# A change to a kernel

A Trainium2 kernel in Tile. Each change is traced through the code before it is run; then its result is given, and at the end why.

## The inputs

From the reference program:

~~~python
kernel_name = 'mk_gnn_resnorm_d1_gnn_r8_a28e6c'
def setup_inputs(seed: int=0):
    np.random.seed(seed)
    _w = jnp.asarray
    def _rec_inputs():
        import jax
        import jax.numpy as jnp
        _gk = jax.random.key(seed)
        x = -0.0005121 + 1.001 * jax.random.normal(jax.random.fold_in(_gk, 1), (6250, 64), jnp.float32)
        src = jax.random.randint(jax.random.fold_in(_gk, 2), (200000,), 0, 6250, jnp.int32)
        dst = jax.random.randint(jax.random.fold_in(_gk, 3), (200000,), 0, 6250, jnp.int32)
        _o = jnp.argsort(dst, stable=True)
        src = src[_o]
        dst = dst[_o]
        edge_attr_32 = 0.000196303 + 1.00016 * jax.random.normal(jax.random.fold_in(_gk, 11), (200000, 32), jnp.float32)
        edge_attr_9 = 1.05584e-05 + 1.00008 * jax.random.normal(jax.random.fold_in(_gk, 12), (200000, 9), jnp.float32)
        node_vec = 0.00452826 + 1.00397 * jax.random.normal(jax.random.fold_in(_gk, 14), (6250,), jnp.float32)
        return (x, src, dst, edge_attr_32, edge_attr_9, node_vec)
    x, src, dst, edge_attr_32, edge_attr_9, node_vec = _rec_inputs()
    def _L0_gnn_setup():
        import jax, jax.numpy as jnp
        import numpy as np
        N = 6250
        E = 100000
        F = 64
        M = 9
        D = 32
        H = 64
        AVG_DEG = E / N
        key = jax.random.key(seed)
        ks = jax.random.split(key, 14)
        features = jax.random.normal(ks[0], (N, F), jnp.float32)
        edge_index = jax.random.randint(ks[1], (2, E), 0, N)
        edge_attr = jax.random.normal(ks[2], (E, D), jnp.float32)
        edge_sh = jax.random.normal(ks[3], (E, M), jnp.float32)
        c_noise = jax.random.normal(ks[4], (N,), jnp.float32)
        W1 = jax.random.normal(ks[5], (D, H), jnp.float32) / np.sqrt(D)
        b1 = jnp.zeros((H,), jnp.float32)
        W2 = jax.random.normal(ks[6], (H, M), jnp.float32) / np.sqrt(H)
        b2 = jnp.zeros((M,), jnp.float32)
        W_tp = jax.random.normal(ks[7], (F, M, F), jnp.float32) / np.sqrt(F * M)
        Wn1 = jax.random.normal(ks[8], (1, H), jnp.float32)
        bn1 = jnp.zeros((H,), jnp.float32)
        Wn2 = jax.random.normal(ks[9], (H, 2 * F), jnp.float32) / np.sqrt(H)
        bn2 = jnp.zeros((2 * F,), jnp.float32)
        return dict(features=features, edge_index=edge_index, edge_attr=edge_attr, edge_sh=edge_sh, c_noise=c_noise, W1=W1, b1=b1, W2=W2, b2=b2, W_tp=W_tp, Wn1=Wn1, bn1=bn1, Wn2=Wn2, bn2=bn2)
    _L0_gnn_all = _L0_gnn_setup()
    _L0_gnn_in = {k: v for k, v in _L0_gnn_all.items() if k in ('W1', 'b1', 'W2', 'b2', 'W_tp', 'Wn1', 'bn1', 'Wn2', 'bn2')}
    del _L0_gnn_all
    return {'x': x, 'src': src, 'dst': dst, 'edge_attr_32': edge_attr_32, 'edge_attr_9': edge_attr_9, 'node_vec': node_vec, 'L0_gnn_W1': _L0_gnn_in['W1'], 'L0_gnn_b1': _L0_gnn_in['b1'], 'L0_gnn_W2': _L0_gnn_in['W2'], 'L0_gnn_b2': _L0_gnn_in['b2'], 'L0_gnn_W_tp': _L0_gnn_in['W_tp'], 'L0_gnn_Wn1': _L0_gnn_in['Wn1'], 'L0_gnn_bn1': _L0_gnn_in['bn1'], 'L0_gnn_Wn2': _L0_gnn_in['Wn2'], 'L0_gnn_bn2': _L0_gnn_in['bn2']}
~~~

## The kernel

This version passes the check below.

~~~python
from contextlib import ExitStack
import concourse.bass as bass
import concourse.tile as tile
from concourse import mybir
from concourse._compat import with_exitstack
F32 = mybir.dt.float32
I32 = mybir.dt.int32
F16 = mybir.dt.float16
F32R = mybir.dt.float32r
AF = mybir.ActivationFunctionType
ALU = mybir.AluOpType
AX = mybir.AxisListType
P = 128
N, F, M, D, H, E = 6250, 64, 9, 32, 64, 200000
NJ = 49
NPAD = P * NJ
NT = (E + P - 1) // P
KB = 16
NBLK = (NT + KB - 1) // KB
W = 8
WM = W * M
ZT = 8
FB = 2
AHEAD = 6
LB = 2
Q = 4
J = 7
SPG = range(7, NBLK, 6)
SPR = 22
EPS = 1e-5
KH = 8
NROW = NPAD + P
NACC = 4
def rows(ap, n):
    return bass.AP(tensor=ap.tensor, offset=ap.offset, ap=[[0, n]] + [list(s) for s in ap.ap])
def pair(q):
    return [g for g in (2 * q - 1, 2 * q) if 0 <= g < NBLK]
def picked(g):
    return Q - (3 * g % 8 < 3)
def tiles(g):
    return min(KB, NT - g * KB)
@with_exitstack
def gnn_resnorm_kernel(ctx: ExitStack, tc: tile.TileContext, x, src, dst, dst_row, ea, sh, cn,
                       w1, b1, w2, b2, wtp, wn1, bn1, wn2, bn2, out):
    nc = tc.nc
    consts = ctx.enter_context(tc.tile_pool(name="consts", bufs=1))
    dram = ctx.enter_context(tc.tile_pool(name="dram", bufs=1, space=bass.MemoryType.DRAM))
    src_i = consts.tile([P, NBLK * KB], I32)
    dst_i = consts.tile([P, NBLK * KB], I32)
    w1bd = consts.tile([P, 2 * H], F32)
    b1c = consts.tile([P, 1], F32)
    w2bd = consts.tile([P, 2, M], F32)
    b2r = consts.tile([P, M], F32)
    wtc2 = consts.tile([P, 5, F], F32)
    flag_i = consts.tile([1, 1], I32)
    gam = consts.tile([P, NJ, F], F32)
    xb = consts.tile([P, NJ, F], F32)
    eps = consts.tile([P, 1], F32)
    with ExitStack() as fast:
        loads = fast.enter_context(tc.tile_pool(name="loads", bufs=3))
        work = fast.enter_context(tc.tile_pool(name="work", bufs=2))
        gath = fast.enter_context(tc.tile_pool(name="gath", bufs=AHEAD + 1))
        keep = fast.enter_context(tc.tile_pool(name="keep", bufs=1))
        psum = fast.enter_context(tc.tile_pool(name="psum", bufs=1, space=bass.MemoryType.PSUM))
        late = fast.enter_context(tc.tile_pool(name="late", bufs=2))
        hs, hs_dma = {}, {}
        def gather(g):
            hs[g] = gath.tile([P, KB, F], F32, tag="hs", name=f"hs{g}")
            hs_dma[g] = [nc.gpsimd.indirect_dma_start(
                out=hs[g][:, t - g * KB, :], out_offset=None, in_=x,
                in_offset=bass.IndirectOffsetOnAxis(ap=src_i[:, t:t + 1], axis=0))
                for t in range(g * KB + (g in SPG), g * KB + tiles(g) - picked(g))]
        src_r = keep.tile([len(SPG), P], I32)
        def load_rows(g, e0):
            for e in range(e0, min(e0 + SPR, P), 8):
                n = min(8, min(e0 + SPR, P) - e)
                _, vs = nc.values_load_multi_w_load_instructions(
                    src_r[SPG.index(g):SPG.index(g) + 1, e:e + n], engines=[mybir.EngineType.SP],
                    min_val=0, max_val=NPAD - 1,
                    skip_runtime_bounds_check_because="src is below N, as for the gathers")
                for k in range(n):
                    nc.sync.dma_start(hs[g][e + k:e + k + 1, 0, :], x[bass.ds(vs[k], 1), :])
        ident = keep.tile([P, P], F32)
        ident2 = keep.tile([P, F], F32)
        w2p = keep.tile([P, D], F32)
        b2c = keep.tile([P, 1], F32)
        xs = [keep.tile([P, J, F, J], F32R, name=f"xs{i}") for i in range(2)]
        wi = keep.tile([P, W], F32)
        nf = keep.tile([P, 2 * P], F32)
        lo = keep.tile([P, NBLK], F32)
        nk = keep.tile([P, J], F32)
        li = keep.tile([P, J], F32)
        zt = keep.tile([P, 4, 5, KB, W], F32)
        rel = keep.tile([P, NBLK * KB], F32)
        nid = keep.tile([P, NBLK], F32)
        first_f = keep.tile([KB, NBLK], F32)
        bad = keep.tile([P, 4], F32)
        ext = keep.tile([P, 4], F32)
        C = NBLK * Q
        jl = keep.tile([P, C], F32)
        kd = dram.tile([C, P], F16, name="kd")
        cn_d = dram.tile([P, NJ], F32, name="cn_d")
        cn_v = cn_d.rearrange("p j -> (p j)")
        wn1c = keep.tile([H, 1], F32)
        bn1c = keep.tile([H, 1], F32)
        wn2a = keep.tile([H + 1, 2 * F], F32)
        ht = [keep.tile([H + 1, 4, P], F32, name=f"ht{k}") for k in range(2)]
        def setup(temp):
            for t in (w1bd, w2bd, w2p, b2c):
                nc.vector.memset(t, 0.0)
            nc.sync.dma_start(src_i[:, 0:AHEAD * KB], src[:, 0:AHEAD * KB])
            for q in range(4):
                nc.sync.dma_start(w1bd[q * D:(q + 1) * D, (q % 2) * H:(q % 2 + 1) * H], w1)
            nc.sync.dma_start(src_i[:, AHEAD * KB:], src[:, AHEAD * KB:])
            xb_r = xb.rearrange("p j f -> p (j f)")
            row_i = xb_r[0:1, 0:NBLK * KB].bitcast(I32)
            nc.scalar.dma_start(row_i, dst[0:1, :])
            first_i = temp.tile([NBLK, KB], I32)
            nc.scalar.dma_start(first_i, dst[0].rearrange("(g k) -> g k", k=KB))
            cn_j = temp.tile([NJ, P], F32)
            nc.scalar.dma_start(cn_j, cn)
            for s in range(2):
                nc.scalar.dma_start(b1c[s * H:(s + 1) * H, :], b1.unsqueeze(1))
            xk = gam.rearrange("p (h l) f -> p h (l f)", h=J)
            x_v = x.rearrange("(p h l) f -> p h (l f)", h=J, l=J)
            for h0, h1 in ((0, 2), (2, 4), (4, 7)):
                nc.scalar.dma_start(xk[:, h0:h1, :], x_v[:, h0:h1, :])
            load(0)
            for s in range(2):
                nc.sync.dma_start(w2p[s * H:(s + 1) * H, s * M:(s + 1) * M], w2)
            nc.sync.dma_start(dst_i, dst)
            lo_i = temp.tile([P, NBLK], I32)
            nc.gpsimd.iota(lo_i, pattern=[[P, NBLK // 2], [P, 2]], base=-P, channel_multiplier=0)
            n_i = temp.tile([P, 2 * P], I32)
            nc.gpsimd.iota(n_i, pattern=[[1, 2 * P]], base=0, channel_multiplier=0)
            sel_i = temp.tile([KB, P], I32)
            nc.gpsimd.iota(sel_i, pattern=[[1, P]], base=0, channel_multiplier=-W)
            p_i = temp.tile([P, 1], I32)
            nc.gpsimd.iota(p_i, pattern=[[1, 1]], base=0, channel_multiplier=1)
            nk_i = temp.tile([P, J], I32)
            nc.gpsimd.iota(nk_i, pattern=[[P, J]], base=0, channel_multiplier=1)
            for g in range(AHEAD):
                gather(g)
            one = temp.tile([1, 1], F32)
            nc.vector.memset(one, 0.0)
            one_o = temp.tile([1, 1], F32)
            nc.scalar.activation(one_o, one, AF.Silu)
            row_f = xb_r[0:1, NBLK * KB:2 * NBLK * KB]
            nc.scalar.copy(row_f, row_i)
            first_t = temp.tile([NBLK, KB], F32)
            nc.scalar.copy(first_t, first_i)
            nc.vector.tensor_copy(nf, n_i)
            pf = temp.tile([P, 1], F32)
            nc.vector.tensor_copy(pf, p_i)
            nc.vector.tensor_scalar(ident, nf[:, 0:P], pf, None, op0=ALU.is_equal)
            nc.vector.tensor_add(ident2, ident[:, 0:F], ident[:, F:P])
            zero = temp.tile([P, 1], F32)
            nc.vector.memset(zero, 0.0)
            for k in range(2):
                nc.vector.memset(ht[k][H:H + 1], 1.0)
            nc.vector.memset(wtc2[F:P, 4], 0.0)
            ones1 = temp.tile([1, P], F32)
            nc.vector.memset(ones1, 1.0)
            nc.vector.memset(eps, EPS)
            nc.vector.tensor_copy(nk, nk_i)
            nc.vector.tensor_copy(wi, n_i[:, 0:W])
            nc.vector.tensor_copy(li, n_i[:, 0:J])
            zt_r = zt.rearrange("p a c k w -> p (a c k w)")
            s_f, kp, kh, rest, t0, t1 = [zt_r[:, k * C:(k + 1) * C] for k in range(6)]
            ti = [t.bitcast(I32) for t in (t0, t1)]
            s_f = s_f.rearrange("p (g k) -> p g k", k=Q)
            nc.vector.tensor_copy(s_f[:, 0:NBLK - 1, :],
                                  src_i.rearrange("p (g k) -> p g k", k=KB)[:, 0:NBLK - 1, KB - Q:])
            nc.vector.tensor_copy(s_f[:, NBLK - 1, :], src_i[:, NT - Q:NT])
            s_f = s_f.rearrange("p g k -> p (g k)")
            nc.vector.tensor_scalar(ti[0], s_f, 2675.0, None, op0=ALU.mult)
            nc.vector.tensor_scalar(ti[0], ti[0], 17, None, op0=ALU.logical_shift_right)
            nc.vector.tensor_copy(kp, ti[0])
            nc.vector.scalar_tensor_tensor(rest, kp, -float(J * J), s_f, op0=ALU.mult, op1=ALU.add)
            nc.vector.tensor_scalar(ti[1], rest, 37.0, None, op0=ALU.mult)
            nc.vector.tensor_scalar(ti[1], ti[1], 8, None, op0=ALU.logical_shift_right)
            nc.vector.tensor_scalar(kh, ti[1], float(P), None, op0=ALU.mult)
            kf = s_f
            nc.vector.tensor_add(kf, kp, kh)
            for c0 in range(0, C, P):
                n = min(P, C - c0)
                p_kt = psum.tile([P, P], F32, tag=("s", "r")[c0 // P % 2], name=f"p_kt{c0}")
                nc.tensor.transpose(p_kt[0:n], kf[:, c0:c0 + n], ident)
                kt = t1[:, c0 // 2:c0 // 2 + P // 2].bitcast(F16)
                nc.scalar.copy(kt[0:n], p_kt[0:n])
                nc.sync.dma_start(kd[c0:c0 + n, :], kt[0:n])
            nc.vector.scalar_tensor_tensor(jl, kh, -float(J) / P, rest, op0=ALU.mult, op1=ALU.add)
            hidden(0, act=False)
            load_keys(0)
            load_keys(LB)
            for c in range(KB // 4):
                for s in range(2):
                    q = c * D + s * M
                    nc.sync.dma_start(b2c[q:q + M, :], b2.unsqueeze(1))
            rel_v = rel.rearrange("p (a b c) -> p a b c", a=2, b=2)
            dst_v = dst_i.rearrange("p (a b c) -> p a b c", a=2, b=2)
            row_v = row_f.rearrange("p (a b c) -> p a b c", a=2, b=2)
            def base(a_):
                p_b = psum.tile([P, 2, KB * P // 4], F32, tag="p1", name=f"p_b{a_}")
                for b_ in range(2):
                    nc.tensor.matmul(p_b[:, b_, 0:NBLK * KB // 4], ones1, row_v[:, a_, b_, :], start=True, stop=True)
                nc.vector.tensor_sub(rel_v[:, a_], dst_v[:, a_], p_b[:, :, 0:NBLK * KB // 4])
            nc.vector.tensor_copy(lo, lo_i)
            sel_a = temp.tile([KB, P], F32)
            nc.vector.tensor_scalar(sel_a, sel_i, -0.5, None, op0=ALU.is_gt)
            sel = temp.tile([KB, P], F32)
            nc.vector.scalar_tensor_tensor(sel, sel_i, W - 0.5, sel_a, op0=ALU.is_lt, op1=ALU.mult)
            pw_i = temp.tile([P, 1], I32)
            nc.vector.tensor_scalar(pw_i, p_i, W - 1, None, op0=ALU.bitwise_and)
            pw = temp.tile([P, 1], F32)
            nc.vector.tensor_copy(pw, pw_i)
            def ids():
                p_nid = psum.tile([P, NBLK], F32, tag="s", name="p_nid")
                nc.tensor.matmul(p_nid, sel, first_f, start=True, stop=True)
                nc.vector.scalar_tensor_tensor(nid, p_nid, pw, lo, op0=ALU.add, op1=ALU.subtract)
            def between(h):
                if h == 0:
                    p_f = psum.tile([KB, NBLK], F32, tag="s", name="p_f")
                    nc.tensor.matmul(p_f, first_t, ident[0:NBLK, 0:NBLK], start=True, stop=True)
                    nc.scalar.copy(first_f, p_f)
                elif h == 1:
                    keys(0)
                    hots(0, 0, Q)
                elif h == 3:
                    p_cn = psum.tile([P, NJ], F32, tag="s", name="p_cn")
                    nc.tensor.matmul(p_cn, cn_j, ident[0:NJ, 0:NJ], start=True, stop=True)
                    cn_s = temp.tile([P, NJ], F32)
                    nc.scalar.copy(cn_s, p_cn)
                    nc.sync.dma_start(cn_d, cn_s)
                    nc.sync.dma_start(wn1c, wn1.rearrange("o h -> h o"))
                    nc.sync.dma_start(bn1c, bn1.unsqueeze(1))
                    gate_load(0)
                    nc.sync.dma_start(wn2a[0:H, :], wn2)
                    nc.sync.dma_start(wn2a[H:H + 1, :], bn2.unsqueeze(0))
                    for q in range(2):
                        n = (M + 1 - q) // 2
                        nc.sync.dma_start(wtc2[q * F:(q + 1) * F, 0:n, :], wtp[:, q:M:2, :])
                    load(LB)
                    with nc.allow_non_contiguous_dma(reason="2048 words, once"):
                        nc.sync.dma_start(src_r, src[:, SPG[0] * KB:NBLK * KB:6 * KB].rearrange("p g -> g p"))
            for h in range(J):
                xh = gam[:, h * J:(h + 1) * J, :].rearrange("p l f -> p f l")
                xp = psum.tile([P, F, J], F32, tag="px" if h in (2, 3) else "pz", name=f"x{h}", bufs=2)
                nc.scalar.copy(xp, xh)
                nc.scalar.copy(xs[0][:, h], xh)
                nc.vector.tensor_sub(xs[1][:, h], xp, xs[0][:, h].bitcast(F32))
                if h == 1:
                    hidden_act(0)
                between(h)
            pick(0, 0)
            keys(1)
            hots(1, 0, Q)
            base(0)
            near(0)
            second(0)
            pick(0, 1)
            base(1)
            nc.vector.memset(rel[:, NT:], 0.0)
            if E % P:
                nc.vector.memset(rel[E % P:, NT - 1:NT], 0.0)
            for f in weights(0):
                f()
            ids()
            hidden(1)
            nc.scalar.copy(zt[F:P, :, 4].rearrange("p a k w -> p a (k w)"),
                           zero[F:P, :, None].to_broadcast([F, 4, P]))
            for t in range(2, Q):
                pick(0, t)
            nc.sync.dma_start(xb, x.rearrange("(j p) f -> p j f", p=P))
            for s in range(2):
                nc.sync.dma_start(w2bd[s * H:(s + 1) * H, s, :], w2)
            nc.sync.dma_start(b2r, rows(b2, P))
        def reach(k):
            if k < 2:
                nc.vector.tensor_reduce(ext[:, k:k + 1], rel, AX.X, (ALU.max, ALU.min)[k])
                return
            at = late.tile([KB, NBLK], F32, tag="at", name="at", bufs=1)
            nc.vector.tensor_sub(at, first_f, lo[0:KB])
            nc.vector.memset(bad, 0.0)
            for i, op in enumerate((ALU.max, ALU.min)):
                nc.vector.tensor_reduce(ext[0:KB, 2 + i:3 + i], at, AX.X, op)
            for i, (n, lim, op) in enumerate(((P, W - 0.5, ALU.is_gt), (P, -0.5, ALU.is_lt),
                                              (KB, 2 * P - W + 0.5, ALU.is_gt), (KB, -0.5, ALU.is_lt))):
                nc.vector.tensor_scalar(bad[0:n, i:i + 1], ext[0:n, i:i + 1], lim, None, op0=op)
            p_bad = psum.tile([1, 4], F32, tag="s", name="p_bad")
            nc.tensor.matmul(p_bad, nf[:, 1:2], bad, start=True, stop=True)
            n_bad = late.tile([1, 1], F32, tag="nb", name="n_bad", bufs=1)
            nc.vector.tensor_reduce(n_bad, p_bad, AX.X, ALU.add)
            nc.vector.tensor_copy(flag_i, n_bad)
        cb = {}
        def gate_load(j0):
            nj = min(4, NJ - j0)
            cb[j0] = loads.tile([H, 4, P], F32, tag="cb", name=f"cb{j0}", bufs=2)
            nc.sync.dma_start(cb[j0][:, :nj].rearrange("h j p -> h (j p)"), rows(cn_v[j0 * P:(j0 + nj) * P], H))
        def gate_hidden(j0):
            nj = min(4, NJ - j0)
            nc.scalar.activation(ht[j0 // 4 % 2][0:H, :nj], cb.pop(j0)[:, :nj], AF.Silu, bias=bn1c, scale=wn1c)
        def gate(j, pe):
            nc.vector.tensor_scalar(gam[:, j, :], pe[:, 0:F], 1.0, 0.25, op0=ALU.add, op1=ALU.mult)
            nc.vector.tensor_add(xb[:, j, :], xb[:, j, :], pe[:, F:2 * F])
        out_v = out.rearrange("(j p) f -> p j f", p=P)
        def finish(j0, j1, sums):
            y = late.tile([P, j1 - j0, F], F32, tag="y", name=f"y{j0}")
            finish_nodes(nc, late, eps, sums, y, gam[:, j0:j1, :], xb[:, j0:j1, :], out_v[:, j0:j1, :], j0)
        ea_t, sh_t, oh_t, kr_t, st, a, zs = {}, {}, {}, {}, {}, {}, {}
        def load(g):
            n = min(LB, NBLK - g)
            e = loads.tile([P, LB, KB * P // 4], F32, tag="ea", name=f"ea{g}")
            nc.sync.dma_start(e[:, :n, :], ea[g:g + n].rearrange("g p c -> p g c"))
            s = loads.tile([P, LB, KB, M], F32, tag="sh", name=f"sh{g}")
            nc.sync.dma_start(s[:, :n].rearrange("p g k m -> p g (k m)"), sh[g:g + n].rearrange("g p c -> p g c"))
            for i in range(n):
                ea_t[g + i] = e[:, i, :]
                sh_t[g + i] = s[:, i]
        def near(g):
            n = min(LB, NBLK - g)
            o = loads.tile([P, LB * KB, W], F32, tag="oh", name=f"oh{g}")
            nc.vector.tensor_tensor(
                o[:, :n * KB, :], rel[:, g * KB:(g + n) * KB].unsqueeze(2).to_broadcast([P, n * KB, W]),
                wi[:, None, :].to_broadcast([P, n * KB, W]), op=ALU.is_equal)
            for i in range(n):
                oh_t[g + i] = o[:, i * KB:(i + 1) * KB, :]
        def load_keys(g):
            n = min(LB, NBLK - g)
            kr = loads.tile([P, LB, Q, P], F16, tag="kr", name=f"kr{g}", bufs=2)
            nc.sync.dma_start(kr[:, 0:n].rearrange("p g t e -> p (g t e)"),
                              rows(kd[g * Q:(g + n) * Q, :].rearrange("c e -> (c e)"), P))
            for i in range(n):
                kr_t[g + i] = kr[:, i, Q - picked(g + i):, :]
        p1_t = {}
        def hidden(g, act=True):
            e = ea_t.pop(g)
            p1 = psum.tile([P, 2, KB * P // 4], F32, tag="p1", name=f"p1_{g}")
            for i in range(2):
                nc.tensor.matmul(p1[:, i, :], w1bd[i * 64:(i + 1) * 64, :], e[i * 64:(i + 1) * 64, :],
                                 start=True, stop=True)
            p1_t[g] = p1
            if act:
                hidden_act(g)
        def hidden_act(g):
            st[g] = work.tile([P, 2, KB * P // 4], F32, tag="st", name=f"st{g}")
            nc.scalar.activation(st[g], p1_t.pop(g), AF.Silu, bias=b1c)
        p2, p2s = {}, {}
        def second(g):
            s = st.pop(g)
            p2[g] = psum.tile([P, 2, 2 * P], F32, tag="s", name=f"p2_{g}")
            for c in range(KB // 4):
                nc.tensor.matmul(p2[g][c * D:(c + 1) * D, 0, :].rearrange("p (i e) -> p i e", i=2), w2p,
                                 s[:, :, c * P:(c + 1) * P], start=True, stop=True)
            p2s[g] = work.tile([P, 2 * P], F32, tag="p2s", name=f"p2s{g}")
            nc.scalar.activation(p2s[g], p2[g][:, 0, :], AF.Identity, bias=b2c)
        def weights(g):
            p, v = p2.pop(g), p2s.pop(g)
            def part(i):
                nc.tensor.transpose(p[:, 1, i * P:(i + 1) * P], v[:, i * P:(i + 1) * P], ident)
                if i == 0:
                    return
                sw = p[:, 0, 0:KB * M].rearrange("p (t m) -> p t m", m=M)
                sh = sh_t.pop(g)
                for i in range(2):
                    nc.vector.tensor_mul(
                        sw[:, 8 * i:8 * i + 8].rearrange("p (s c) m -> p s c m", s=2),
                        p[:, 1, i * P:(i + 1) * P].rearrange("p (c q) -> p c q", q=D)[:, :, 0:2 * M]
                        .rearrange("p c (s m) -> p s c m", s=2),
                        sh[:, 8 * i:8 * i + 8].rearrange("p (s c) m -> p s c m", s=2))
                a[g] = work.tile([P, KB, M, W], F32, tag="a", name=f"a{g}")
                nc.vector.tensor_mul(a[g], oh_t.pop(g)[:, :, None, :].to_broadcast([P, KB, M, W]),
                                     sw.unsqueeze(3).to_broadcast([P, KB, M, W]))
            return [lambda i=i: part(i) for i in range(2)]
        hot_k = {}
        pk_t = {}
        def keys(g):
            pk_t[g] = psum.tile([P, Q, P], F32, tag="r", name=f"pk{g}")
            nc.scalar.copy(pk_t[g][:, 0:picked(g), :], kr_t.pop(g))
        def hots(g, t0, t1):
            for t in range(t0, min(t1, picked(g))):
                hot_k[g, t] = late.tile([P, J, P], F32R, tag="hot_k", name=f"hot_k{g}_{t}", bufs=7)
                nc.vector.tensor_tensor(hot_k[g, t], pk_t[g][:, t, None, :].to_broadcast([P, J, P]),
                                        nk.unsqueeze(2).to_broadcast([P, J, P]), op=ALU.is_equal)
        def pick(g, t, other=()):
            other = [f for fs in other for f in fs]
            q = picked(g) if g < NBLK else 0
            if t >= q:
                for f in other:
                    f()
                return
            px = psum.tile([P, F, J], F32, tag="px", name=f"px{g}_{t}", bufs=2)
            for h in range(J):
                for i in range(2):
                    nc.tensor.matmul(px.rearrange("p f l -> p (f l)"), hot_k[g, t][:, h, :],
                                     xs[i][:, h].rearrange("p f l -> p (f l)"),
                                     start=(h == 0 and i == 0), stop=(h == J - 1 and i == 1))
                    if i == 1 and other:
                        other.pop(0)()
            for f in other:
                f()
            xm = late.tile([P, F, J], F32, tag="xm", name=f"xm{g}_{t}")
            c = (g + 1) * Q - q + t
            nc.vector.scalar_tensor_tensor(xm, li[:, None, :].to_broadcast([P, F, J]), jl[:, c:c + 1], px,
                                           op0=ALU.is_equal, op1=ALU.mult)
            nc.vector.tensor_reduce(hs[g][:, tiles(g) - q + t, :], xm, AX.X, ALU.add)
        def sums(g):
            z = zs[g] = zt[:, g % 4]
            if tiles(g) < KB:
                nc.vector.memset(z[:, :, tiles(g):, :], 0.0)
            return z
        def windows(g):
            nk = tiles(g)
            hsg, ag = hs.pop(g), a.pop(g)
            z = zs[g] if g in zs else sums(g)
            for k0 in range(0, nk, ZT):
                n = min(ZT, nk - k0)
                pz = psum.tile([P, ZT // 2, M, W], F32, tag="pz", name=f"pz{g}_{k0}", bufs=2)
                for k in range(n):
                    v = k % 2
                    mm = nc.tensor.matmul(pz[v * F:(v + 1) * F, k // 2].rearrange("p m w -> p (m w)"),
                                          hsg[:, k0 + k, :], ag[:, k0 + k].rearrange("p m w -> p (m w)"),
                                          start=True, stop=True)
                    if k0 + k == 0:
                        for d in hs_dma.pop(g)[(g not in SPG):]:
                            tc.add_manual_dep(mm.ins, d.ins.name, mybir.DependencyInfo(
                                mybir.DependencyClass.Sync, mybir.DependencyReason.DATA), reason="rows of the group")
                for v in range(2):
                    for h in range(2):
                        nc.scalar.copy(
                            z[h * F:(h + 1) * F, 0:5 - h, k0 + v:k0 + n:2, :].rearrange("p m k w -> p k m w"),
                            pz[v * F:(v + 1) * F, 0:(n + 1 - v) // 2, h:M:2, :])
        r, hot, carry, yt = {}, {}, {}, {}
        def halves(q, pr):
            n = len(pair(q))
            r[q] = work.tile([P, 2, 2, F], F32R, tag="r", name=f"r{q}")
            nc.scalar.copy(r[q][:, 0:n, 0], pr)
            nc.vector.tensor_sub(r[q][:, 0:n, 1], pr, r[q][:, 0:n, 0].bitcast(F32))
            for g in pair(q):
                hot[g] = work.tile([P, 2 * P], F32R, tag="c", name=f"c{g}")
                nc.vector.tensor_scalar(hot[g], nf, nid[:, g:g + 1], None, op0=ALU.is_equal)
        def project(q):
            gs = pair(q)
            pt = psum.tile([P, 2, 4 * P], F32, tag="p1", name=f"pt{q}")
            z = [zs.pop(g).rearrange("p c k w -> p c (k w)") for g in gs]
            if len(gs) == 1:
                for c in range(5):
                    nc.tensor.matmul(pt[:, 0, 0:F], z[0][:, c], wtc2[:, c, :], start=(c == 0), stop=(c == 4))
                halves(q, pt[:, 0, 0:F].unsqueeze(1))
                return []
            for c in range(5):
                for h in range(2):
                    nc.tensor.matmul(pt[h * F:(h + 1) * F, 0, 0:P], wtc2[:, c, :], z[h][:, c],
                                     start=(c == 0), stop=(c == 4))
            rt = work.tile([P, P], F32, tag="rt", name=f"rt{q}")
            nc.scalar.copy(rt, pt[:, 0, 0:P])
            def turn():
                nc.tensor.transpose(pt[:, 1, 0:P], rt, ident)
                halves(q, pt[:, 1, 0:P].rearrange("p (g f) -> p g f", g=2))
            return [lambda: None, lambda: None, turn]
        def place(q, pd):
            gs = pair(q)
            def part(k):
                nc.tensor.matmul(pd, r[q][:, k].rearrange("p s f -> p (s f)"), hot.pop(gs[k]),
                                 start=(k == 0), stop=(k == len(gs) - 1))
                if k == len(gs) - 1:
                    r.pop(q)
                    if q < NJ:
                        carry[q] = work.tile([P, P], F32, tag="carry", name=f"carry{q}")
                        nc.scalar.copy(carry[q], pd[:, P:2 * P])
                    if q > 0:
                        yt[q - 1] = work.tile([P, P], F32, tag="yt", name=f"yt{q}", bufs=3)
                        nc.vector.tensor_add(yt[q - 1], pd[:, 0:P], carry.pop(q - 1))
            return [lambda k=k: part(k) for k in range(len(gs))]
        def bring(j0, j1, py):
            def part(j):
                nc.tensor.matmul(py[:, j - j0], yt.pop(j), ident2, start=True, stop=True)
                if j == j1 - 1:
                    finish(j0, j1, py[:, 0:j1 - j0])
            return [lambda j=j: part(j) for j in range(j0, j1)]
        def nodes(i):
            ps = psum.tile([P, 4, P], F32, tag="s", name=f"ps{i}")
            parts = []
            if 0 <= i - 2 < NJ:
                def product(j=i - 2):
                    nc.tensor.matmul(ps[:, 2], ht[j // 4 % 2][:, j % 4], wn2a, start=True, stop=True)
                parts.append(product)
            if i % 2 == 0 and i >= 2:
                parts += place(i // 2 - 1, ps[:, 0:2].rearrange("p a n -> p (a n)"))
            j = (i - 5) // 2
            if i % 2 == 1 and i >= 5 and j % FB == FB - 1:
                parts += bring(j + 1 - FB, j + 1, ps[:, 3].rearrange("p (j f) -> p j f", f=F))
            if 0 <= i - 2 < NJ:
                parts.append(lambda: gate(i - 2, ps[:, 2]))
            return parts
        with tc.manual_schedule(), tc.tile_pool(name="temp", bufs=1) as temp:
            setup(temp)
            for i in range(NBLK):
                if i + AHEAD < NBLK:
                    gather(i + AHEAD)
                if i % LB == 0 and i + LB < NBLK:
                    if i > 0:
                        load(i + LB)
                    near(i + LB)
                if i % LB == 1 and i + 1 + LB < NBLK:
                    load_keys(i + 1 + LB)
                if i % 4 == 3 and i + 1 < NJ:
                    gate_load(i + 1)
                for g in SPG:
                    if 0 < g - i <= AHEAD:
                        load_rows(g, (AHEAD - g + i) * SPR)
                more = []
                if i + 2 < NBLK:
                    keys(i + 2)
                    more = [lambda: hots(i + 2, 0, 2)]
                pick(i + 1, 0, [nodes(i), more])
                if i + 2 < NBLK:
                    hots(i + 2, 2, Q)
                if 3 <= i <= 5:
                    reach(i - 3)
                if i + 2 < NBLK:
                    hidden(i + 2)
                if i + 1 < NBLK:
                    second(i + 1)
                if i < NBLK - 2:
                    windows(i)
                turn = project(i // 2) if i % 2 == 1 else []
                if i % 4 == 1 and i - 1 < NJ:
                    gate_hidden(i - 1)
                if i + 1 < NBLK:
                    pick(i + 1, 1, [weights(i + 1), turn])
                for t in range(2, Q):
                    pick(i + 1, t)
                if i == NBLK - 1:
                    for f in turn:
                        f()
                    ps = psum.tile([P, 4, P], F32, tag="s", name="ps_l")
                    for f in place(i // 2, ps[:, 0:2].rearrange("p a n -> p (a n)")):
                        f()
                    py = psum.tile([P, FB, F], F32, tag="r", name="py_l")
                    for f in bring(NJ - 3, NJ - 1, py):
                        f()
                if i >= NBLK - 2:
                    windows(i)
                if i == NBLK - 2:
                    sums(i + 1)
            project(NBLK // 2)
            ps = psum.tile([P, 4, P], F32, tag="s", name="ps_n")
            for f in place(NBLK // 2, ps[:, 0:2].rearrange("p a n -> p (a n)")):
                f()
            for f in bring(NJ - 1, NJ, psum.tile([P, 1, F], F32, tag="r", name="py_n")):
                f()
    bad_n = nc.values_load(flag_i[0:1, 0:1], min_val=0, max_val=4 * P,
                           skip_runtime_bounds_check_because="a count of at most 4 P")
    with tc.If(bad_n > 0):
        general_path(tc, dram, x, dst_row, ea, sh, src_i, dst_i, w1bd, b1c, w2bd, b2r, wtc2,
                     gam, xb, eps, out)
def finish_nodes(nc, work, eps, sums, y, gam, xb, out, tag):
    n = y.shape[1]
    nc.vector.tensor_mul(y, sums, gam)
    nc.vector.tensor_add(y, y, xb)
    mean = work.tile([P, n], F32, tag="mean", name=f"mean{tag}")
    nc.vector.tensor_reduce(mean, y, AX.X, ALU.add)
    nc.vector.tensor_scalar(mean, mean, 1.0 / F, None, op0=ALU.mult)
    nc.vector.tensor_sub(y, y, mean.unsqueeze(2).to_broadcast([P, n, F]))
    sq = work.tile([P, n, F], F32, tag="sq", name=f"sq{tag}")
    nc.vector.tensor_mul(sq, y, y)
    var = work.tile([P, n], F32, tag="var", name=f"var{tag}")
    nc.vector.tensor_reduce(var, sq, AX.X, ALU.add)
    nc.scalar.activation(var, var, AF.Sqrt, bias=eps, scale=1.0 / F)
    nc.vector.reciprocal(var, var)
    o = work.tile([P, n, F], F32, tag="o", name=f"o{tag}")
    nc.vector.tensor_mul(o, y, var.unsqueeze(2).to_broadcast([P, n, F]))
    nc.sync.dma_start(out, o)
def general_path(tc, dram, x, dst_row, ea, sh, src_i, dst_i, w1bd, b1c, w2bd, b2r, wtc,
                 gam, xb, eps, out):
    nc = tc.nc
    with ExitStack() as ctx:
        loads = ctx.enter_context(tc.tile_pool(name="g_loads", bufs=2))
        work = ctx.enter_context(tc.tile_pool(name="g_work", bufs=1))
        keep = ctx.enter_context(tc.tile_pool(name="g_keep", bufs=1))
        psum = ctx.enter_context(tc.tile_pool(name="g_psum", bufs=1, space=bass.MemoryType.PSUM))
        jp = keep.tile([P, P], I32)
        nc.gpsimd.iota(jp, pattern=[[1, P]], base=0, channel_multiplier=-1)
        before = keep.tile([P, P], F32)
        nc.vector.tensor_scalar(before, jp, 0.0, None, op0=ALU.is_lt)
        spare_i = keep.tile([P, 1], I32)
        nc.gpsimd.iota(spare_i, pattern=[[1, 1]], base=NPAD, channel_multiplier=1)
        spare = keep.tile([P, 1], F32)
        nc.vector.tensor_copy(spare, spare_i)
        dst_f = keep.tile([P, NBLK * KB], F32)
        nc.vector.tensor_copy(dst_f, dst_i)
        to_spare = keep.tile([P, NBLK * KB], F32)
        nc.vector.tensor_scalar(to_spare, dst_f, -1.0, spare, op0=ALU.mult, op1=ALU.add)
        zero = work.tile([P, NROW * F // P], F32, tag="outer", name="zero")
        nc.vector.memset(zero, 0.0)
        acc = []
        for r in range(NACC):
            a = dram.tile([NROW, F], F32, name=f"acc{r}")
            nc.scalar.dma_start(a.rearrange("(p j) f -> p (j f)", p=P), zero)
            acc.append(a)
        for b in range(NBLK):
            c0 = b * KB
            nk = min(KB, NT - c0)
            ea_t = loads.tile([P, KB * P // 4], F32, tag="ea", name=f"g_ea{b}")
            nc.sync.dma_start(ea_t, ea[b])
            sh_t = loads.tile([P, KB, M], F32, tag="sh", name=f"g_sh{b}")
            nc.sync.dma_start(sh_t, sh[b].rearrange("p (k m) -> p k m", m=M))
            db = loads.tile([P, KB, P], I32, tag="db", name=f"g_db{b}", bufs=1)
            nc.sync.dma_start(db.rearrange("p k e -> p (k e)"), rows(dst_row[b], P))
            st = []
            for i in range(2):
                p1 = psum.tile([P, KB * P // 4], F32, tag="mlp1", name=f"g_p1_{b}_{i}")
                nc.tensor.matmul(p1, w1bd[i * 64:(i + 1) * 64, :], ea_t[i * 64:(i + 1) * 64, :],
                                 start=True, stop=True)
                s = work.tile([P, KB * P // 4], F32, tag=f"st{i}", name=f"g_st{b}_{i}")
                nc.scalar.activation(s, p1, AF.Silu, bias=b1c)
                st.append(s)
            p2 = psum.tile([P, KB, M], F32, tag="mlp2", name=f"g_p2_{b}")
            for i in range(2):
                for c in range(KB // 4):
                    nc.tensor.matmul(p2.rearrange("p (i s c) m -> p i s c m", i=2, s=2)[:, i, :, c, :],
                                     st[i][:, c * P:(c + 1) * P], w2bd,
                                     start=True, stop=True)
            sw = work.tile([P, KB, M], F32, tag="sw", name=f"g_sw{b}")
            nc.vector.tensor_add(sw, p2, b2r[:, None, :].to_broadcast([P, KB, M]))
            nc.vector.tensor_mul(sw, sw, sh_t)
            same = work.tile([P, KB, P], F32, tag="same", name=f"g_same{b}")
            nc.vector.tensor_tensor(same, db, dst_i[:, c0:c0 + KB].unsqueeze(2).to_broadcast([P, KB, P]),
                                    op=ALU.is_equal)
            earlier = work.tile([P, KB, P], F32, tag="earlier", name=f"g_earlier{b}")
            nc.vector.tensor_mul(earlier, same, before[:, None, :].to_broadcast([P, KB, P]))
            cnt = work.tile([P, KB], F32, tag="cnt", name=f"g_cnt{b}")
            nc.vector.tensor_reduce(cnt, earlier, AX.X, ALU.max)
            off = work.tile([P, KB], F32, tag="off", name=f"g_off{b}")
            nc.vector.tensor_mul(off, cnt, to_spare[:, c0:c0 + KB])
            row = work.tile([P, KB], I32, tag="row", name=f"g_row{b}", bufs=2)
            nc.vector.tensor_add(row, off, dst_f[:, c0:c0 + KB])
            for h0 in range(0, nk, KH):
                i = (c0 + h0) // KH
                kh = min(KH, nk - h0)
                hsi = loads.tile([P, KH, F], F32, tag="hs", name=f"g_hs{i}")
                for k in range(kh):
                    t = c0 + h0 + k
                    nc.gpsimd.indirect_dma_start(
                        out=hsi[:, k, :], out_offset=None, in_=x,
                        in_offset=bass.IndirectOffsetOnAxis(ap=src_i[:, t:t + 1], axis=0))
                u = work.tile([P, KH, M, F], F32, tag="outer", name=f"g_u{i}")
                for k in range(0, kh, 4):
                    n = min(4, kh - k)
                    nc.vector.tensor_mul(
                        u[:, k:k + n],
                        hsi[:, k:k + n, None, :].to_broadcast([P, n, M, F]),
                        sw[:, h0 + k:h0 + k + n, :].unsqueeze(3).to_broadcast([P, n, M, F]))
                pm = psum.tile([P, KH, F], F32, tag="pm", name=f"g_pm{i}", bufs=2)
                for k in range(kh):
                    pz = psum.tile([P, 8, P], F32, tag="pz", name=f"g_pz{i}_{k}", bufs=2)
                    for c in range(4):
                        nc.tensor.matmul(pz[:, c, :], u[:, k, 2 * c:2 * c + 2, :], same[:, h0 + k, :],
                                         start=True, stop=True)
                    nc.tensor.matmul(pz[0:F, 4, :], u[:, k, M - 1, :], same[:, h0 + k, :],
                                     start=True, stop=True)
                    z = work.tile([P, 5, P], F32, tag="z", name=f"g_z{i}_{k}", bufs=2)
                    nc.scalar.copy(z[:, 0:4, :], pz[:, 0:4, :])
                    nc.vector.tensor_copy(z[0:F, 4, :], pz[0:F, 4, :])
                    for c in range(4):
                        nc.tensor.matmul(pm[:, k, :], z[:, c, :], wtc[:, c, :], start=(c == 0), stop=False)
                    nc.tensor.matmul(pm[:, k, :], z[0:F, 4, :], wtc[0:F, 4, :], start=False, stop=True)
                msg = work.tile([P, KH, F], F32, tag="msg", name=f"g_msg{i}", bufs=2)
                nc.scalar.copy(msg[:, :kh, :], pm[:, :kh, :])
                for k in range(kh):
                    nc.gpsimd.indirect_dma_start(
                        out=acc[k % NACC], in_=msg[:, k, :], in_offset=None,
                        out_offset=bass.IndirectOffsetOnAxis(ap=row[:, h0 + k:h0 + k + 1], axis=0),
                        compute_op=ALU.add)
        JC = 7
        out_v = out.rearrange("(j p) f -> p j f", p=P)
        acc_v = [a[0:NPAD, :].rearrange("(j p) f -> p j f", p=P) for a in acc]
        for j0 in range(0, NJ, JC):
            js = slice(j0, j0 + JC)
            a = [work.tile([P, JC, F], F32, tag=f"a{r}", name=f"g_a{r}_{j0}") for r in range(NACC)]
            for r in range(NACC):
                (nc.sync if r % 2 == 0 else nc.scalar).dma_start(a[r], acc_v[r][:, js, :])
            nc.vector.tensor_add(a[0], a[0], a[1])
            nc.vector.tensor_add(a[2], a[2], a[3])
            nc.vector.tensor_add(a[0], a[0], a[2])
            finish_nodes(nc, work, eps, a[0], a[0], gam[:, js, :], xb[:, js, :], out_v[:, js, :], f"g{j0}")
_INS = ['x', 'src', 'dst', 'dst_row', 'ea', 'sh', 'cn', 'w1', 'b1', 'w2', 'b2', 'wtp',
        'wn1', 'bn1', 'wn2', 'bn2']
def kernel(x, src, dst, edge_attr_32, edge_attr_9, node_vec, L0_gnn_W1, L0_gnn_b1, L0_gnn_W2,
           L0_gnn_b2, L0_gnn_W_tp, L0_gnn_Wn1, L0_gnn_bn1, L0_gnn_Wn2, L0_gnn_bn2):
    import numpy as np
    import concourse.bacc as bacc
    from concourse.bass_utils import run_bass_kernel_spmd as run
    def padded(a, n, fill=0):
        a = np.asarray(a)
        p = np.full((n,) + a.shape[1:], fill, a.dtype)
        p[:a.shape[0]] = a
        return p
    ne = NBLK * KB * P
    dst_p = padded(dst, ne, N)
    lay = {
        'x': padded(x, NPAD),
        'src': padded(src, ne).reshape(-1, P).T,
        'dst': dst_p.reshape(-1, P).T,
        'dst_row': dst_p.reshape(NBLK, KB * P),
        'ea': padded(edge_attr_32, ne).reshape(NBLK, 4, KB * P // 4, D).transpose(0, 1, 3, 2)
              .reshape(NBLK, 4 * D, KB * P // 4),
        'sh': padded(edge_attr_9, ne).reshape(NBLK, KB, P, M).transpose(0, 2, 1, 3)
              .reshape(NBLK, P, KB * M),
        'cn': padded(node_vec, NPAD).reshape(P, NJ).T,
        'w1': L0_gnn_W1, 'b1': L0_gnn_b1, 'w2': L0_gnn_W2, 'b2': L0_gnn_b2, 'wtp': L0_gnn_W_tp,
        'wn1': L0_gnn_Wn1, 'bn1': L0_gnn_bn1, 'wn2': L0_gnn_Wn2, 'bn2': L0_gnn_bn2,
    }
    nc = bacc.Bacc("TRN2", target_bir_lowering=False, num_devices=1)
    arrays, args = {}, []
    for name in _INS:
        a = np.ascontiguousarray(lay[name])
        arrays[f"in_{name}_dram"] = a
        args.append(nc.dram_tensor(f"in_{name}_dram", a.shape, mybir.dt.from_np(a.dtype),
                                   kind="ExternalInput").ap())
    args.append(nc.dram_tensor("out_dram", (NPAD, F), F32, kind="ExternalOutput").ap())
    with tile.TileContext(nc) as tc:
        gnn_resnorm_kernel(tc, *args)
    r = run(nc, [arrays], core_ids=[0])
    return r.results[0]["out_dram"][:N]
~~~

## The check

Each version is built for the chip and then run in the instruction-level simulator with its race detector on. The run must end, and the outputs must be finite and agree with the reference within bounds. A version can fail by a data race, a semaphore race, a deadlock, NaN or inf, wrong values, a read of memory that it has not written, or a refusal by the build. The simulator fills memory that was never written with NaN and refuses most reads of bytes that still belong to an earlier tile. Tile gives a tile its slot at its first write; tiles of one tag take their slots in the order in which the code first writes them, while other ready work may be reordered; a deadlock over slots is found when the kernel is built. The race detector takes semaphore waits and drains, with what follows from them, as order. Queue order serves between TensorE's matmuls and transposes, except in the row-tile case below; on another engine it does not order a compute instruction's write after an earlier compute instruction's read, whatever the distance. It also counts as data races, when nothing orders them, two engines on one PSUM bank and 32-partition quadrant, reads included; two matmuls from different row tiles of one tiling mode into one bank and quadrant; and two Pool instructions in which different Q7 cores both read or both write the same 16 partitions, the cores being counted from each operand's start partition. A wait on an engine's compute instruction covers its earlier compute instructions. Most reads of SBUF or PSUM bytes last written under another tensor's name are refused, padding included.

## Change 1, to the kernel above

~~~diff
--- before.py
+++ after.py
@@ -25,8 +25,8 @@
 LB = 2
 Q = 4
 J = 7
-SPG = range(7, NBLK, 6)
-SPR = 22
+SPG = range(7, NBLK, 5)
+SPR = 26
 EPS = 1e-5
 KH = 8
 NROW = NPAD + P
@@ -72,8 +72,8 @@
                 for t in range(g * KB + (g in SPG), g * KB + tiles(g) - picked(g))]
         src_r = keep.tile([len(SPG), P], I32)
         def load_rows(g, e0):
-            for e in range(e0, min(e0 + SPR, P), 8):
-                n = min(8, min(e0 + SPR, P) - e)
+            for e in range(e0, min(e0 + SPR, P), SPR // 2):
+                n = min(SPR // 2, min(e0 + SPR, P) - e)
                 _, vs = nc.values_load_multi_w_load_instructions(
                     src_r[SPG.index(g):SPG.index(g) + 1, e:e + n], engines=[mybir.EngineType.SP],
                     min_val=0, max_val=NPAD - 1,
@@ -242,7 +242,7 @@
                         nc.sync.dma_start(wtc2[q * F:(q + 1) * F, 0:n, :], wtp[:, q:M:2, :])
                     load(LB)
                     with nc.allow_non_contiguous_dma(reason="2048 words, once"):
-                        nc.sync.dma_start(src_r, src[:, SPG[0] * KB:NBLK * KB:6 * KB].rearrange("p g -> g p"))
+                        nc.sync.dma_start(src_r, src[:, SPG[0] * KB:NBLK * KB:5 * KB].rearrange("p g -> g p"))
             for h in range(J):
                 xh = gam[:, h * J:(h + 1) * J, :].rearrange("p l f -> p f l")
                 xp = psum.tile([P, F, J], F32, tag="px" if h in (2, 3) else "pz", name=f"x{h}", bufs=2)
@@ -304,9 +304,11 @@
             nc.vector.tensor_scalar(gam[:, j, :], pe[:, 0:F], 1.0, 0.25, op0=ALU.add, op1=ALU.mult)
             nc.vector.tensor_add(xb[:, j, :], xb[:, j, :], pe[:, F:2 * F])
         out_v = out.rearrange("(j p) f -> p j f", p=P)
+        stores = []
         def finish(j0, j1, sums):
             y = late.tile([P, j1 - j0, F], F32, tag="y", name=f"y{j0}")
-            finish_nodes(nc, late, eps, sums, y, gam[:, j0:j1, :], xb[:, j0:j1, :], out_v[:, j0:j1, :], j0)
+            o = finish_nodes(nc, late, eps, sums, y, gam[:, j0:j1, :], xb[:, j0:j1, :], j0)
+            stores.append(lambda: nc.sync.dma_start(out_v[:, j0:j1, :], o))
         ea_t, sh_t, oh_t, kr_t, st, a, zs = {}, {}, {}, {}, {}, {}, {}
         def load(g):
             n = min(LB, NBLK - g)
@@ -413,7 +415,7 @@
             nk = tiles(g)
             hsg, ag = hs.pop(g), a.pop(g)
             z = zs[g] if g in zs else sums(g)
-            for k0 in range(0, nk, ZT):
+            for k0 in reversed(range(0, nk, ZT)) if nk < KB else range(0, nk, ZT):
                 n = min(ZT, nk - k0)
                 pz = psum.tile([P, ZT // 2, M, W], F32, tag="pz", name=f"pz{g}_{k0}", bufs=2)
                 for k in range(n):
@@ -427,7 +429,7 @@
                                 mybir.DependencyClass.Sync, mybir.DependencyReason.DATA), reason="rows of the group")
                 for v in range(2):
                     for h in range(2):
-                        nc.scalar.copy(
+                        (nc.vector.tensor_copy if v and g >= NBLK - 2 else nc.scalar.copy)(
                             z[h * F:(h + 1) * F, 0:5 - h, k0 + v:k0 + n:2, :].rearrange("p m k w -> p k m w"),
                             pz[v * F:(v + 1) * F, 0:(n + 1 - v) // 2, h:M:2, :])
         r, hot, carry, yt = {}, {}, {}, {}
@@ -458,19 +460,25 @@
                 nc.tensor.transpose(pt[:, 1, 0:P], rt, ident)
                 halves(q, pt[:, 1, 0:P].rearrange("p (g f) -> p g f", g=2))
             return [lambda: None, lambda: None, turn]
-        def place(q, pd):
+        def place(q, pd, last=None):
             gs = pair(q)
             def part(k):
                 nc.tensor.matmul(pd, r[q][:, k].rearrange("p s f -> p (s f)"), hot.pop(gs[k]),
-                                 start=(k == 0), stop=(k == len(gs) - 1))
-                if k == len(gs) - 1:
-                    r.pop(q)
-                    if q < NJ:
-                        carry[q] = work.tile([P, P], F32, tag="carry", name=f"carry{q}")
-                        nc.scalar.copy(carry[q], pd[:, P:2 * P])
-                    if q > 0:
-                        yt[q - 1] = work.tile([P, P], F32, tag="yt", name=f"yt{q}", bufs=3)
-                        nc.vector.tensor_add(yt[q - 1], pd[:, 0:P], carry.pop(q - 1))
+                                 start=(k == 0), stop=(k == len(gs) - 1 and not last))
+                if k < len(gs) - 1:
+                    return
+                r.pop(q)
+                if last:
+                    nc.tensor.matmul(pd[:, P:2 * P], r.pop(last)[:, 0].rearrange("p s f -> p (s f)"),
+                                     hot.pop(pair(last)[0])[:, 0:P], start=False, stop=True)
+                    yt[q] = work.tile([P, P], F32, tag="yt", name=f"yt{last}", bufs=3)
+                    nc.scalar.copy(yt[q], pd[:, P:2 * P])
+                else:
+                    carry[q] = work.tile([P, P], F32, tag="carry", name=f"carry{q}")
+                    nc.scalar.copy(carry[q], pd[:, P:2 * P])
+                if q > 0:
+                    yt[q - 1] = work.tile([P, P], F32, tag="yt", name=f"yt{q}", bufs=3)
+                    nc.vector.tensor_add(yt[q - 1], pd[:, 0:P], carry.pop(q - 1))
             return [lambda k=k: part(k) for k in range(len(gs))]
         def bring(j0, j1, py):
             def part(j):
@@ -498,6 +506,8 @@
             for i in range(NBLK):
                 if i + AHEAD < NBLK:
                     gather(i + AHEAD)
+                while stores:
+                    stores.pop(0)()
                 if i % LB == 0 and i + LB < NBLK:
                     if i > 0:
                         load(i + LB)
@@ -507,7 +517,7 @@
                 if i % 4 == 3 and i + 1 < NJ:
                     gate_load(i + 1)
                 for g in SPG:
-                    if 0 < g - i <= AHEAD:
+                    if 0 < g - i <= AHEAD and (AHEAD - g + i) * SPR < P:
                         load_rows(g, (AHEAD - g + i) * SPR)
                 more = []
                 if i + 2 < NBLK:
@@ -524,38 +534,33 @@
                     second(i + 1)
                 if i < NBLK - 2:
                     windows(i)
-                turn = project(i // 2) if i % 2 == 1 else []
+                turn = project(i // 2) if i % 2 == 1 and i < NBLK - 1 else []
                 if i % 4 == 1 and i - 1 < NJ:
                     gate_hidden(i - 1)
                 if i + 1 < NBLK:
                     pick(i + 1, 1, [weights(i + 1), turn])
                 for t in range(2, Q):
                     pick(i + 1, t)
-                if i == NBLK - 1:
-                    for f in turn:
-                        f()
-                    ps = psum.tile([P, 4, P], F32, tag="s", name="ps_l")
-                    for f in place(i // 2, ps[:, 0:2].rearrange("p a n -> p (a n)")):
-                        f()
-                    py = psum.tile([P, FB, F], F32, tag="r", name="py_l")
-                    for f in bring(NJ - 3, NJ - 1, py):
-                        f()
+                if i == NBLK - 2:
+                    sums(i + 1)
                 if i >= NBLK - 2:
                     windows(i)
-                if i == NBLK - 2:
-                    sums(i + 1)
+            turn = project(NBLK // 2 - 1)
             project(NBLK // 2)
-            ps = psum.tile([P, 4, P], F32, tag="s", name="ps_n")
-            for f in place(NBLK // 2, ps[:, 0:2].rearrange("p a n -> p (a n)")):
+            for f in turn:
                 f()
-            for f in bring(NJ - 1, NJ, psum.tile([P, 1, F], F32, tag="r", name="py_n")):
+            ps = psum.tile([P, 2 * P], F32, tag="s", name="ps_n")
+            py = psum.tile([P, 3, F], F32, tag="r", name="py_n")
+            for f in place(NBLK // 2 - 1, ps, NBLK // 2) + bring(NJ - 3, NJ, py):
                 f()
+            while stores:
+                stores.pop(0)()
     bad_n = nc.values_load(flag_i[0:1, 0:1], min_val=0, max_val=4 * P,
                            skip_runtime_bounds_check_because="a count of at most 4 P")
     with tc.If(bad_n > 0):
         general_path(tc, dram, x, dst_row, ea, sh, src_i, dst_i, w1bd, b1c, w2bd, b2r, wtc2,
                      gam, xb, eps, out)
-def finish_nodes(nc, work, eps, sums, y, gam, xb, out, tag):
+def finish_nodes(nc, work, eps, sums, y, gam, xb, tag):
     n = y.shape[1]
     nc.vector.tensor_mul(y, sums, gam)
     nc.vector.tensor_add(y, y, xb)
@@ -571,7 +576,7 @@
     nc.vector.reciprocal(var, var)
     o = work.tile([P, n, F], F32, tag="o", name=f"o{tag}")
     nc.vector.tensor_mul(o, y, var.unsqueeze(2).to_broadcast([P, n, F]))
-    nc.sync.dma_start(out, o)
+    return o
 def general_path(tc, dram, x, dst_row, ea, sh, src_i, dst_i, w1bd, b1c, w2bd, b2r, wtc,
                  gam, xb, eps, out):
     nc = tc.nc
@@ -684,7 +689,8 @@
             nc.vector.tensor_add(a[0], a[0], a[1])
             nc.vector.tensor_add(a[2], a[2], a[3])
             nc.vector.tensor_add(a[0], a[0], a[2])
-            finish_nodes(nc, work, eps, a[0], a[0], gam[:, js, :], xb[:, js, :], out_v[:, js, :], f"g{j0}")
+            o = finish_nodes(nc, work, eps, a[0], a[0], gam[:, js, :], xb[:, js, :], f"g{j0}")
+            nc.sync.dma_start(out_v[:, js, :], o)
 _INS = ['x', 'src', 'dst', 'dst_row', 'ea', 'sh', 'cn', 'w1', 'b1', 'w2', 'b2', 'wtp',
         'wn1', 'bn1', 'wn2', 'bn2']
 def kernel(x, src, dst, edge_attr_32, edge_attr_9, node_vec, L0_gnn_W1, L0_gnn_b1, L0_gnn_W2,
~~~

### Trace

1. The hunks in order.
 - `SPG` step 6→5 and `SPR` 22→26.
 - `load_rows` chunk 8→13.
 - `src_r` source stride 6*KB→5*KB.
 - `finish` defers its store through the list `stores`; `finish_nodes` returns `o`.
 - `windows` reverses `k0` on a short group (tag `pz`) and moves some copies to VectorE.
 - `place` gains `last` (tags `carry`, `yt`).
 - The loop drains `stores`, guards `load_rows`, skips the last `project` and calls `sums(i + 1)` earlier.
 - The tail is rewritten (tags `p1`, `rt`, `r`, `c`, `s`, `yt`).
 - `general_path` stores `o` itself.

2. Constants. NT = 1563, NBLK = 98, `tiles(97)` = 1563-1552 = 11. `range(7, 98, 5)` is 7, 12, ..., 97, which is 19 groups. The slice `src[:, 112:1568:80]` also has 19 columns (112+18*80 = 1552), so `src_r` [19, 128] matches.

3. `load_rows`. Does every partition get its row? With `SPR` 26 the calls start at 0, 26, 52, 78 and 104. Each makes chunks of 13; the last call makes 104..116 and then 117..127 with n = min(13, 11) = 11. That is 128 rows. The sixth call would start at 130, and `(AHEAD - g + i) * SPR < P` drops it. For g=7 the calls fall at i=1..5; for g=97 at i=91..95. Groups 5 apart would meet only at the dropped call, so one group is served per trip. Thirteen SP registers are loaded at once instead of eight; the register limit is not printed.

4. Deferred stores. `o` is late-bound inside a lambda: is it the right tile? `j0, j1, o` are locals of one call of `finish`, so each lambda keeps its own. The tag `o` has 2 slots, and `while stores: stores.pop(0)()` runs on the next trip, before another `finish`. The tail drains the rest. `general_path` issues its own store. Nothing is lost.

5. Space. The last `finish` now has 3 nodes, so `y`, `sq` and `o` grow from 512 to 768 B in two slots each, +1536 B. A sum padded to 32 B gives:
 - consts 39680
 - loads 27008
 - work 27136
 - gath 28672
 - keep 51712
 - late 33856 (25088 of it `hot_k`)
 - temp 4608

 The total is 212672 B. The Trainium skill's SBUF page gives about 208 KiB usable. It fits narrowly. PSUM is s 1, p1 2, px 2, pz 2, r 1: 8 banks, all used, and `p1` has exactly one slot (`bufs=1`, [P, 2, 512] fp32 = 4 KiB).

6. `windows(97)`. The order of `k0` is 8, then 0. At 8, n=3: v=0 takes k=0, 2 (two columns, z 8:11:2), v=1 takes k=1 (one column). Those hs columns 8..10 come from `pick` (tiles 7..10). The manual dependencies hang on `k0 + k == 0`, which now comes second but still precedes the gathered columns 0..6. The VectorE copies read one PSUM operand and write SBUF fp32, which is legal; ScalarE and VectorE copies touch the same bank at different column tiles, v=0 on partitions 0-63 and v=1 on 64-127, hence different quadrants. `sums(97)` writes `zt[:, 1]`, last used for group 93 and read by `project(47)` at i=95, earlier in code.

7. `place(48, ps, 49)`. `pair(48)` = 95, 96 and `pair(49)` = [97]. The full-width matmuls start and continue the group on `pd`; the third adds `r[49]` into `pd[:, P:2 * P]` with `start=False`, on bits that are set. `yt[48]` comes from that, `yt[47]` from `pd[:, 0:P] + carry.pop(47)`, with `carry[47]` made by `nodes(96)`. `yt[46]` also came from there, so the three slots hold 46, 47, 48 for `bring(46, 49)`. The arithmetic closes.

8. The tail's order. The code is `turn = project(NBLK // 2 - 1)`, then `project(NBLK // 2)`, and only then `for f in turn: f()`. Who holds `p1`?
 - `project(48)` writes `pt48` and copies `rt`; its `turn` still has `nc.tensor.transpose(pt[:, 1, 0:P], rt, ident)` and `halves`, both on `pt48`.
 - `project(49)` first writes `pt49`, tag `p1`, the same single slot.

 So `pt49`'s first matmul waits for the release of `pt48`, and that release depends on accessors that the code issues later. In the removed tail, `turn` ran at i=97 before `project(49)`; that order is gone.

9. Can reordering save it? The transpose into `pt48` needs only `rt`, but under `tc.manual_schedule()` it stays behind the blocked `pt49` matmul. Next comes `halves(48, ...)`, whose `nc.scalar.copy(r[q][:, 0:n, 0], pr)` reads `pt48` and first-writes `r48`, work tag `r`. But `halves(49)` sits inside `project(49)`, so `r49` is the earlier tile of tag `r` in code order and must be first written before `r48`. `r49` is a copy out of `pt49`. The cycle is: `pt49` waits for `pt48`'s release; that waits for the read that writes `r48`; `r48` comes after `r49`; `r49` needs `pt49`. The two slots of `r` do not break it, because the order is of first writes. Tag `c` repeats it: `c97` is coded before `c95` and `c96`.

10. Is there a second holder? Tag `c` has two slots for three hots, with `c97` read last in `place`. `c96` could take the slot of `c95` after part 0, so this alone need not block. It does not matter after step 9.

11. Does the steady loop share the pattern? At odd i the order is `hidden(i + 2)` with its activation, `project`, then `turn` inside `pick(i + 1, 1)`, before the next `hidden`. There `p1` is handed over cleanly, so only the tail is at fault.

12. Weighing. The row loads, stores, window split, placement arithmetic and space close. The single `p1` slot is wanted by `project(49)` while `project(48)`'s `turn` is still to come, and `tc.manual_schedule()`, like the order of tag `r`, rules out scheduling `turn` first. This does not depend on timing, and the build's slot assignment should meet it before any simulation. The forecast is a deadlock over slots at build.

Verdict before the run: it deadlocks (chance of passing: 6 in 100).

### Result

The version deadlocked.

~~~text
DeadlockException: Deadlock detected!
Tile pt49_25438 (needed by I-25439, InstMatmult from kernel.py::450) is waiting for a slot of tag 'p1' of pool 'psum' (bufs=1); all of that tag's slots are held by pt48_25425.
If the tiles on a line above must be live at the same time, raise bufs= for their tag or give some of them another tag.
  line 729, in kernel: with tile.TileContext(nc) as tc:
~~~

## Trying a fix

Steps 8 and 9 found it: `pt49` waits for the one `p1` slot, which `pt48` holds until the deferred `turn`. The repair tried here runs `turn` first. Step 10's hots then matter: `c97` needs the slot of `c95`, so perhaps part 0 of `place` must also precede `project(NBLK // 2)`.

~~~diff
--- before.py
+++ after.py
@@ -546,11 +546,12 @@
                 if i >= NBLK - 2:
                     windows(i)
-            turn = project(NBLK // 2 - 1)
-            project(NBLK // 2)
-            for f in turn:
+            for f in project(NBLK // 2 - 1):
                 f()
             ps = psum.tile([P, 2 * P], F32, tag="s", name="ps_n")
             py = psum.tile([P, 3, F], F32, tag="r", name="py_n")
-            for f in place(NBLK // 2 - 1, ps, NBLK // 2) + bring(NJ - 3, NJ, py):
+            parts = place(NBLK // 2 - 1, ps, NBLK // 2)
+            parts.pop(0)()
+            project(NBLK // 2)
+            for f in parts + bring(NJ - 3, NJ, py):
                 f()
             while stores:
~~~

`pt48` has all its readers before `pt49`, and `r48` precedes `r49`. Part 0 uses up `c95` before `c97` is written, so two slots of `c` serve three hots in code order. The accumulation in `ps_n` stays open across `project(49)`, but that writes only the `p1` banks. No tile is added; the margin stays. Left over are the thirteen SP registers per load and the partial-width third matmul. Chance of passing: 86 in 100.

The patched version passed the check.

The run confirms the reordered tail as a whole; the patched version was not run on a chip. The patch cures the fault, because the reads of `pt48` now precede `pt49`. It gives up issuing the products of `project(49)` before `turn`. The patched version does not test part 0 alone, so "part 0 of `place` must also precede" is unproven.

## Why change 1 failed

A PSUM tile takes a slot of its tag at its first write, and a tag with `bufs=1` has none until every access to the previous tile is done. The last closure in `turn` makes such accesses, and tag `r` keeps its copy out of `pt48` into `r48` behind the first write of `r49`, which reads `pt49`. Before the change, the last trip ran `for f in turn: f()` ahead of that call.

On a chip. The build stops while the instructions are being ordered, so no program exists and nothing reaches a chip.

The trace in hindsight. Step 8 decided it, and step 9's argument on tag `r` holds.

Step 9 has a false sentence: "Tag `c` repeats it". `c95` and `c96` are computed from `nf` and `nid`, not from `pt48`, so tag `c` does not close that cycle. The patched version does not test the worry of step 10, since it writes `c95` and `c96` before `c97` and runs part 0 in between.

Step 6 says "gathered columns 0..6". Group 97 is in `SPG`, so the gathers fill columns 1..6, and column 0 comes from `load_rows`.

The byte total in step 5 recounts to 212672, below the limit. Step 3 left the register limit open; the patched version keeps the chunks of 13 and passed, so thirteen registers at once fit.

To carry over. When a change moves deferred closures behind another call of the function that made them, list the tiles those closures still read or write, and compare each tag's `bufs` with the number of such tiles live when the second call makes its first write. Where a tag is full, check whether those closures can still be scheduled first, or whether the order of first writes in another tag forbids it.
